# A change to a kernel

A Trainium2 kernel in raw Bass. Each change is traced through the code before it is run; then its result is given, and at the end why.

## The inputs

From the reference program:

~~~python
kernel_name = 'mk_xattn_ffn_d1_seqx_r4_76f07a'
~~~

The reference program's inputs, by name, type and shape:

~~~text
x: float32 [4, 1024, 256]
ctx_1024: float32 [4, 77, 256]
L0_xattn_Wq: float32 [256, 256]
L0_xattn_bq: float32 [256]
L0_xattn_Wk: float32 [256, 16]
L0_xattn_bk: float32 [16]
L0_xattn_Wv: float32 [256, 16]
L0_xattn_bv: float32 [16]
L0_xattn_Wo: float32 [256, 256]
L0_xattn_bo: float32 [256]
L0_ffn_W1: float32 [256, 1024]
L0_ffn_b1: float32 [1024]
L0_ffn_W2: float32 [1024, 256]
L0_ffn_b2: float32 [256]
~~~

## The kernel

This version passes the check below. Parts that the changes do not touch are left out, as marked.

~~~python
import concourse.bass as bass
from concourse import mybir
from contextlib import ExitStack
F32 = mybir.dt.float32
F32R = mybir.dt.float32r
ALU = mybir.AluOpType
ACT = mybir.ActivationFunctionType
AX = mybir.AxisListType
P = 128
NB, SEQ, D = 4, 1024, 256
KEYS = 77
HEADS, DH = 16, 16
FF = 1024
BLK = 512
NT = BLK // P
NBLK = NB * SEQ // BLK
BLK_PER_B = SEQ // BLK
KC = D // P
FC = FF // P
HH = P // DH
HALVES = HEADS // HH
GH = HH // 2
SROW = HH * KEYS
GROW = GH * KEYS
PC = -(-SROW // P)
PW = PC * P
PAIRS = 3
UNITS = HALVES * NT
SCALE = float(DH) ** -0.5
EPS = 1e-5
HI, LO = 0, 1
PASSES = ((HI, HI), (LO, HI), (HI, LO))
def xattn_ffn(nc, x, ctx, Wq, bq, Wk, bk, Wv, bv, Wo, bo, W1, b1, W2, b2, out):
# ... lines 34 to 36 left out
    def sb(name, shape, dt=F32):
        return stack.enter_context(nc.sbuf_tensor(name, shape, dt))
    def sem(name):
        return stack.enter_context(nc.semaphore(name))
    def f(ap):
        return ap.bitcast(F32)
    with stack:
        ident = sb("ident", [P, P])
        wq = sb("wq", [P, 2, KC, D], F32R)
        wo = sb("wo", [P, 2, KC, D], F32R)
        w1 = sb("w1", [P, 2, KC, FF], F32R)
        w2 = sb("w2", [P, 2, FC, D], F32R)
        bq_sb = sb("bq_sb", [P, KC])
        b1_sb = sb("b1_sb", [P, FC])
        bk_sb = sb("bk_sb", [P, 1])
        bo_bc = sb("bo_bc", [P, D])
        b2_bc = sb("b2_bc", [P, D])
        bv_bc = sb("bv_bc", [KEYS, DH])
        eps_sb = sb("eps_sb", [P, 1])
        k_rep = sb("k_rep", [P, 2, NB * KEYS])
        v_rows = sb("v_rows", [P, PC, 2, NB, DH])
        k_mask = sb("k_mask", [P, HH])
        v_mask = sb("v_mask", [P, 2, PAIRS, GH])
        k_cur = sb("k_cur", [P, 2, HH, KEYS], F32R)
        v_cur = sb("v_cur", [P, 2, PAIRS, 2, P], F32R)
        x_sb = sb("x_sb", [P, NT, D])
        xb = sb("xb", [P, NT, D])
        xn = sb("xn", [P, NT, D])
        xnT = sb("xnT", [P, 2, KC, BLK], F32R)
        qT = sb("qT", [P, 2, KC, BLK], F32R)
        s_sub = sb("s_sub", [P, 2, PW])
        e_f = sb("e_f", [P, 2, PW])
        pT = sb("pT", [P, 2, HALVES, PC, BLK], F32R)
# ... lines 70 to 72 left out
        x2 = sb("x2", [P, NT, D])
        x2b = sb("x2b", [P, NT, D])
        xn2 = sb("xn2", [P, NT, D])
# ... lines 76 to 78 left out
        mv = [sb(f"mv{n}", [P, NT, 2]) for n in (1, 2)]
        nmean = [sb(f"nmean{n}", [P, NT]) for n in (1, 2)]
        lnv = [sb(f"lnv{n}", [P, NT]) for n in (1, 2)]
        rstd = [sb(f"rstd{n}", [P, NT]) for n in (1, 2)]
        with ExitStack() as early:
            def tmp(name, shape):
                return early.enter_context(nc.sbuf_tensor(name, shape, F32))
            w1_raw = tmp("w1_raw", [P, KC, FF])
# ... lines 87 to 96 left out
        hT = sb("hT", [P, 2, FC, BLK], F32R)
        sel = x2b[0:KEYS, :, :].rearrange("k t d -> k (t d)")[:, 0:PW]
        s_ps = stack.enter_context(nc.psum_tensor("s_ps", [P, 4, 512], F32))
        t_ps = stack.enter_context(nc.psum_tensor("t_ps", [P, 2, 512], F32))
        g_ps = stack.enter_context(nc.psum_tensor("g_ps", [P, 2, 512], F32))
        t_flat = t_ps[:, :, :].rearrange("p a b -> p (a b)")
        kv_loaded, wk_loaded = sem("kv_loaded"), sem("wk_loaded")
        bias_loaded, wq_loaded, wo_loaded = sem("bias_loaded"), sem("wq_loaded"), sem("wo_loaded")
        w1_loaded, w2_loaded = sem("w1_loaded"), sem("w2_loaded")
        x_loaded, out_stored = sem("x_loaded"), sem("out_stored")
        setup_pool, setup_dve, setup_act, setup_pe = (sem(f"setup_{e}") for e in ("pool", "dve", "act", "pe"))
        w_hi, w_lo = sem("w_hi"), sem("w_lo")
        stats_done = [sem(f"stats{n}_done") for n in (1, 2)]
        aggr_done = [sem(f"aggr{n}_done") for n in (1, 2)]
        nmean_done = [sem(f"nmean{n}_done") for n in (1, 2)]
        lnv_done = [sem(f"lnv{n}_done") for n in (1, 2)]
        rstd_done = [sem(f"rstd{n}_done") for n in (1, 2)]
        xn_done, xn2_done = sem("xn_done"), sem("xn2_done")
        xb_done, x2b_done = sem("xb_done"), sem("x2b_done")
        xnT_ps, xnT_hi, xnT_lo = sem("xnT_ps"), sem("xnT_hi"), sem("xnT_lo")
        q_ps, q_hi, q_lo = sem("q_ps"), sem("q_hi"), sem("q_lo")
        k_ready, v_ready = sem("k_ready"), sem("v_ready")
# ... lines 119 to 122 left out
        o_ps, x2_done = sem("o_ps"), sem("x2_done")
        x2nT_ps, x2nT_hi, x2nT_lo = sem("x2nT_ps"), sem("x2nT_hi"), sem("x2nT_lo")
        h_ps, h_hi, hf_done, h_lo = sem("h_ps"), sem("h_hi"), sem("hf_done"), sem("h_lo")
# ... lines 126 to 131 left out
        pieces = w1_pieces + w2_pieces
        assert len(pieces) == UNITS
        def group_part(g):
            a = (g % 2) * 64
            return slice(a, a + 64), slice(64 - a, 128 - a)
        @block.sync
        def _(eng):
            eng.dma_start(x_sb[:, :, :], x_blk[0]).then_inc(x_loaded, 16)
            eng.dma_start(wq_raw[:, :, :], Wq.rearrange("(c p) n -> p c n", p=P)).then_inc(wq_loaded, 16)
            eng.dma_start(wo_raw[:, :, :], Wo.rearrange("(c p) n -> p c n", p=P)).then_inc(wo_loaded, 16)
            eng.dma_start(w1_raw[:, :, :], W1.rearrange("(c p) n -> p c n", p=P)).then_inc(w1_loaded, 16)
            eng.dma_start(w2_raw[:, :, :], W2.rearrange("(c p) n -> p c n", p=P)).then_inc(w2_loaded, 16)
            def load_next(i):
                eng.wait_ge(xb_done, i + 1)
                eng.dma_start(x_sb[:, :, :], x_blk[i + 1]).then_inc(x_loaded, 16)
            def store(i):
# ... lines 148 to 161 left out
        def _(eng):
# ... lines 163 to 176 left out
            def queries():
                for m in range(KC):
                    mm3(s_ps[:, m, :], lambda a, c: wq[:, a, c, m * P:(m + 1) * P],
                        lambda b, c: xnT[:, b, c, :], range(KC)).then_inc(q_ps, 1)
            def scores(u):
                hf, t = divmod(u, NT)
                for j in range(2):
                    last = mm3(s_ps[:, 2 * (u % 2) + j, 0:GROW],
                               lambda a, c: qT[:, a, hf, t * P:(t + 1) * P],
                               lambda b, c: k_cur[:, b, j * GH:(j + 1) * GH, :].rearrange("p h k -> p (h k)"),
                               [0])
                last.then_inc(score_ps, 1)
            def ffn_in(k):
                mm3(g_ps[:, k % 2, :], lambda a, c: w1[:, a, c, k * P:(k + 1) * P],
                    lambda b, c: x2nT[:, b, c, :], range(KC)).then_inc(h_ps, 1)
            def ffn_out(tp):
                for t in (2 * tp, 2 * tp + 1):
                    last = mm3(g_ps[:, tp, (t % 2) * D:(t % 2 + 1) * D],
                               lambda a, k: hT[:, a, k, t * P:(t + 1) * P],
                               lambda b, k: w2[:, b, k, :], range(FC))
                last.then_inc(y_ps, 1)
            def step(i, ffn, more):
# ... lines 199 to 225 left out
                    eng.wait_ge(h_lo, 8 * i)
                    ffn_out(0)
                if not ffn:
                    eng.wait_ge(w_lo, 1)
                if more:
                    eng.wait_ge(xnT_lo, 2 * (i + 2))
                eng.wait_ge(att_lo, 2 * (i + 1))
# ... lines 233 to 242 left out
                eng.wait_ge(xn2_done, 4 * (i + 1))
                transpose_rows(xn2, x2nT_ps)
                if more:
                    eng.wait_ge(q_lo, 2 * (i + 2))
                    eng.wait_ge(k_ready, i + 2)
                    scores(0)
                    scores(1)
# ... lines 250 to 267 left out
            last.then_inc(setup_pe, 1)
            eng.wait_ge(xn_done, 4)
            transpose_rows(xn, xnT_ps)
            eng.wait_ge(setup_dve, 5)
            eng.wait_ge(setup_pool, 4)
            for c in range(PC):
                last = nc.tensor.matmul(g_ps[:, c // 4, (c % 4) * P:(c % 4 + 1) * P],
                                        sel[:, c * P:(c + 1) * P],
                                        v_all[:, :, :, :].rearrange("k a b d -> k (a b d)"),
                                        start=True, stop=True)
            last.then_inc(setup_pe, 1)
            eng.wait_ge(xnT_lo, 2)
            eng.wait_ge(w_lo, 2)
            queries()
            eng.wait_ge(q_lo, 2)
            eng.wait_ge(k_ready, 1)
            scores(0)
            scores(1)
# ... lines 286 to 292 left out
                if k >= 2:
                    eng.wait_ge(hf_done, 8 * (NBLK - 1) + k - 1)
                ffn_in(k)
            eng.wait_ge(h_lo, 8 * NBLK)
            ffn_out(0)
            ffn_out(1)
        @block.scalar
        def _(eng):
            eng.dma_start(ctx_sb[:, :, :], ctx.rearrange("b k d -> k b d")).then_inc(kv_loaded, 16)
            eng.dma_start(wk_raw[:, :, :], Wk.rearrange("(c p) n -> p c n", p=P)).then_inc(wk_loaded, 16)
            eng.dma_start(wv_sb[:, :, :], Wv.rearrange("(c p) n -> p c n", p=P)).then_inc(wk_loaded, 16)
            for h in range(HH):
                eng.dma_start(bk_sb[h * DH:(h + 1) * DH, :], bk.rearrange("(d a) -> d a", a=1)).then_inc(bias_loaded, 16)
            eng.dma_start(bq_sb[:, :], bq.rearrange("(m p) -> p m", p=P), allow_slow_non_contiguous=True).then_inc(bias_loaded, 16)
            eng.dma_start(b1_sb[:, :], b1.rearrange("(m p) -> p m", p=P), allow_slow_non_contiguous=True).then_inc(bias_loaded, 16)
            eng.dma_start(bv_bc[:, :], bv.partition_broadcast(KEYS)).then_inc(bias_loaded, 16)
            eng.dma_start(bo_bc[:, :], bo.partition_broadcast(P)).then_inc(bias_loaded, 16)
            eng.dma_start(b2_bc[:, :], b2.partition_broadcast(P)).then_inc(bias_loaded, 16)
            def inv_std(n, i):
                eng.wait_ge(nmean_done[n], i + 1)
                nc.scalar.activation(lnv[n][:, :], mv[n][:, :, 1], ACT.Ln, bias=eps_sb[:, :]).then_inc(lnv_done[n], 1)
                eng.wait_ge(lnv_done[n], i + 1)
                nc.scalar.activation(rstd[n][:, :], lnv[n][:, :], ACT.Exp, scale=-0.5).then_inc(rstd_done[n], 1)
# ... lines 316 to 318 left out
                    nc.scalar.activation(dst[:, HI, c, :], t_ps[:, c, :], ACT.Copy).then_inc(done, 1)
            def query_high(i, m):
                eng.wait_ge(q_ps, 2 * i + m + 1)
                nc.scalar.activation(qT[:, HI, m, :], s_ps[:, m, :], ACT.Identity,
                                     bias=bq_sb[:, m:m + 1]).then_inc(q_hi, 1)
            def hidden(i, k):
                eng.wait_ge(h_ps, 8 * i + k + 1)
                nc.scalar.activation(hT[:, HI, k, :], g_ps[:, k % 2, :], ACT.Relu,
# ... lines 327 to 331 left out
            def step(i, ffn, more):
# ... lines 333 to 345 left out
                        raw, high, _, loaded = pieces[k]
                        eng.wait_ge(loaded, 16)
                        nc.scalar.activation(high, raw, ACT.Copy).then_inc(w_hi, 1)
                for g in range(4):
                    num, den = group_part(g)
                    hf = g // 2
                    if g == 1 and more:
                        inv_std(0, i + 1)
                    eng.wait_ge(pv_ps, 4 * i + g + 1)
                    nc.scalar.activation(att[num, hf, :], s_ps[den, g, :], ACT.Ln).then_inc(log_done, 1)
                    eng.wait_ge(log_done, 4 * i + g + 1)
# ... lines 357 to 369 left out
            def att_high(i, hf):
                eng.wait_ge(att_done, 4 * i + 2 * hf + 2)
                nc.scalar.activation(attT[:, HI, hf, :], att[:, hf, :], ACT.Copy).then_inc(att_hi, 1)
            eng.preload_act_table_set("natural_log_exp_and_others")
            eng.wait_ge(setup_pe, 1)
            nc.scalar.activation(ctxT[:, :, :], s_ps[:, 0:KC, 0:NB * KEYS], ACT.Copy).then_inc(setup_act, 1)
            eng.wait_ge(setup_dve, 2)
            inv_std(0, 0)
            eng.wait_ge(bias_loaded, 16 * (HH + 5))
            eng.wait_ge(setup_pe, 2)
            nc.scalar.activation(k_rep[:, HI, :].bitcast(F32R), s_ps[:, 2, 0:NB * KEYS], ACT.Identity,
                                 bias=bk_sb[:, :]).then_inc(setup_act, 1)
            rows_high(xnT, xnT_ps, xnT_hi, 0)
            for raw, high, loaded in ((wo_raw, wo, wo_loaded), (wq_raw, wq, wq_loaded)):
                eng.wait_ge(loaded, 16)
                nc.scalar.activation(high[:, HI, :, :], raw[:, :, :], ACT.Copy).then_inc(w_hi, 1)
            query_high(0, 0)
            query_high(0, 1)
            step(0, False, True)
            step(1, True, True)
            with eng.Fori(2, NBLK - 1) as i:
                step(i, True, True)
            step(NBLK - 1, True, False)
# ... lines 393 to 395 left out
        def _(eng):
            def stats(n, src, i, tiles):
                for t in tiles:
                    nc.vector.bn_stats(st[n][:, t, :], src[:, t, :]).then_inc(stats_done[n], 1)
            def moments(n, i):
                for t in range(NT):
                    nc.vector.bn_aggr(mv[n][:, t, :], st[n][:, t, :]).then_inc(aggr_done[n], 1)
                eng.wait_ge(aggr_done[n], 4 * (i + 1))
                nc.vector.tensor_scalar(nmean[n][:, :], mv[n][:, :, 0], -1.0, None, ALU.mult).then_inc(nmean_done[n], 1)
            def rows_low(dst, high_done, done, i):
                for c in range(KC):
                    eng.wait_ge(high_done, 2 * i + c + 1)
                    nc.vector.tensor_tensor(dst[:, LO, c, :], t_ps[:, c, :], f(dst[:, HI, c, :]),
                                            ALU.subtract).then_inc(done, 1)
            def query_low(i, m):
                eng.wait_ge(q_hi, 2 * i + m + 1)
                nc.vector.scalar_tensor_tensor(qT[:, LO, m, :], s_ps[:, m, :], bq_sb[:, m:m + 1],
                                               f(qT[:, HI, m, :]), ALU.add, ALU.subtract).then_inc(q_lo, 1)
            def prob_low(i, k):
                hf, t = divmod(k, NT)
                eng.wait_ge(e_done, 8 * i + k + 1)
# ... lines 417 to 419 left out
            def att_low(i, hf):
                eng.wait_ge(att_hi, 2 * i + hf + 1)
                nc.vector.tensor_tensor(attT[:, LO, hf, :], att[:, hf, :], f(attT[:, HI, hf, :]),
                                        ALU.subtract).then_inc(att_lo, 1)
            def result(i, tp):
                eng.wait_ge(y_ps, 2 * i + tp + 1)
                nc.vector.tensor_tensor(x2b[:, 2 * tp:2 * tp + 2, :],
                                        g_ps[:, tp, :].rearrange("p (t d) -> p t d", d=D),
                                        x2b[:, 2 * tp:2 * tp + 2, :], ALU.add).then_inc(out_done, 1)
            def step(i, ffn, more):
                for k in range(UNITS):
                    eng.wait_ge(score_ps, 8 * i + k + 1)
                    s = s_ps[:, 2 * (k % 2):2 * (k % 2) + 2, 0:GROW].rearrange("p j (h k) -> p j h k", k=KEYS)
                    m = smax[:, k % 2, :].rearrange("p (j h) -> p j h", j=2)
                    nc.vector.tensor_reduce(m, s, AX.X, ALU.max).then_inc(max_done, 1)
                    if k >= 2:
                        prob_low(i, k - 2)
                        eng.wait_ge(subT_ps, 8 * i + k - 1)
                    eng.wait_ge(max_done, 8 * i + k + 1)
                    nc.vector.tensor_tensor(s_sub[:, k % 2, 0:SROW].rearrange("p (j h k) -> p j h k", j=2, k=KEYS),
                                            s, m.unsqueeze(3).broadcast_to([P, 2, GH, KEYS]),
                                            ALU.subtract).then_inc(sub_done, 1)
                    if not ffn:
                        raw, high, low, _ = pieces[k]
                        eng.wait_ge(w_hi, 2 + k + 1)
                        nc.vector.tensor_tensor(low, raw, f(high), ALU.subtract).then_inc(w_lo, 1)
                prob_low(i, UNITS - 2)
                prob_low(i, UNITS - 1)
                if more:
                    eng.wait_ge(x_loaded, 16 * (i + 2))
                    stats(0, x_sb, i + 1, range(NT))
                    eng.wait_ge(stats_done[0], 4 * (i + 2))
                for g in range(4):
                    num, _ = group_part(g)
                    if g == 1 and more:
                        moments(0, i + 1)
                    eng.wait_ge(inv_done, 4 * i + g + 1)
                    nc.vector.tensor_tensor(att[num, g // 2, :], s_ps[num, g, :], att[num, g // 2, :],
                                            ALU.mult).then_inc(att_done, 1)
# ... lines 459 to 477 left out
                moments(1, i)
                if more:
                    query_low(i + 1, 1)
                if ffn:
                    result(i - 1, 1)
                rows_low(x2nT, x2nT_hi, x2nT_lo, i)
            nc.vector.memset(eps_sb[:, :], EPS)
# ... lines 485 to 489 left out
            stats(0, x_sb, 0, range(NT))
            eng.wait_ge(stats_done[0], 4)
            moments(0, 0)
            eng.wait_ge(bias_loaded, 16 * (HH + 5))
            eng.wait_ge(setup_pe, 3)
            nc.vector.tensor_tensor(v_f[:, :, :], s_ps[0:KEYS, 3, 0:NB * DH].rearrange("k (b d) -> k b d", d=DH),
                                    bv_bc[:, :].unsqueeze(1).broadcast_to([KEYS, NB, DH]), ALU.add).then_inc(setup_dve, 1)
# ... lines 497 to 501 left out
            eng.wait_ge(setup_act, 2)
            nc.vector.scalar_tensor_tensor(k_rep[:, LO, :].bitcast(F32R), s_ps[:, 2, 0:NB * KEYS], bk_sb[:, :],
                                           k_rep[:, HI, :], ALU.add, ALU.subtract).then_inc(setup_dve, 1)
            rows_low(xnT, xnT_hi, xnT_lo, 0)
            for n, (raw, w) in enumerate(((wo_raw, wo), (wq_raw, wq))):
                eng.wait_ge(w_hi, n + 1)
                nc.vector.tensor_tensor(w[:, LO, :, :], raw[:, :, :], f(w[:, HI, :, :]),
                                        ALU.subtract).then_inc(w_lo, 1)
            eng.wait_ge(setup_pe, 4)
            nc.vector.tensor_copy(v_rows[:, 0:4, :, :, :].rearrange("p c a b d -> p (c a b d)"),
                                  g_ps[:, 0, :])
            nc.vector.tensor_copy(v_rows[:, 4, :, :, :].rearrange("p a b d -> p (a b d)"),
                                  g_ps[:, 1, 0:P]).then_inc(setup_dve, 1)
            query_low(0, 0)
            query_low(0, 1)
            step(0, False, True)
            step(1, True, True)
            with eng.Fori(2, NBLK - 1) as i:
                step(i, True, True)
            step(NBLK - 1, True, False)
            result(NBLK - 1, 0)
            result(NBLK - 1, 1)
        @block.gpsimd
        def _(eng):
            def normed(n, dst, src, done):
                for t in range(NT):
                    nc.gpsimd.tensor_scalar(dst[:, t, :], src[:, t, :], nmean[n][:, t:t + 1],
                                            rstd[n][:, t:t + 1], ALU.add, ALU.mult).then_inc(done, 1)
            def plus_row(dst, src, row):
                return nc.gpsimd.tensor_tensor(dst[:, :, :], src[:, :, :],
                                               row[:, :].unsqueeze(1).broadcast_to([P, NT, D]), ALU.add)
            def keys(i):
                b = i // BLK_PER_B
                for a in (HI, LO):
                    last = nc.gpsimd.tensor_tensor(
                        k_cur[:, a, :, :], k_rep[:, a, bass.ds(b * KEYS, KEYS)].unsqueeze(1).broadcast_to([P, HH, KEYS]),
                        k_mask[:, :].unsqueeze(2).broadcast_to([P, HH, KEYS]), ALU.mult)
                last.then_inc(k_ready, 1)
            def values(i, groups):
                b = i // BLK_PER_B
                for gg in groups:
                    num, _ = group_part(gg)
                    for a in (HI, LO):
                        last = nc.gpsimd.tensor_tensor(
                            v_cur[:, gg, :, a, num].rearrange("p j (h d) -> p j h d", d=DH),
                            v_rows[:, 2 * gg:2 * gg + PAIRS, a, bass.ds(b, 1), :].broadcast_to([P, PAIRS, GH, DH]),
                            v_mask[:, gg, :, :].unsqueeze(3).broadcast_to([P, PAIRS, GH, DH]), ALU.mult)
                if 1 in groups:
                    last.then_inc(v_ready, 1)
            def hidden_low(i, k):
                eng.wait_ge(hf_done, 8 * i + k + 1)
                nc.gpsimd.tensor_tensor(hT[:, LO, k, :], h_f[:, k % 2, :], f(hT[:, HI, k, :]),
                                        ALU.subtract).then_inc(h_lo, 1)
# ... lines 555 to 557 left out
            def step(i, ffn, more, stored):
                if ffn:
                    if stored:
                        eng.wait_ge(out_stored, 32 * (i - 1))
                    x2_plus_bias(i - 1)
                    for k in range(FC):
                        hidden_low(i - 1, k)
                if more:
                    eng.wait_ge(rstd_done[0], i + 2)
                    eng.wait_ge(score_ps, 8 * (i + 1))
                    keys(i + 1)
                    normed(0, xn, x_sb, xn_done)
                    eng.wait_ge(pv_ps, 4 * (i + 1))
                    values(i + 1, [0])
                eng.wait_ge(rstd_done[1], i + 1)
                if more:
                    values(i + 1, [1])
                normed(1, xn2, x2, xn2_done)
                if more:
                    plus_row(xb, x_sb, bo_bc).then_inc(xb_done, 1)
            nc.gpsimd.memset(ident[:, :], 0.0).then_inc(setup_pool, 1)
            eng.wait_ge(setup_pool, 1)
# ... lines 580 to 582 left out
            eng.wait_ge(setup_pool, 2)
            nc.gpsimd.tensor_copy(sel[:, 0:SROW].rearrange("k (h j) -> k h j", j=KEYS),
                                  ident[0:KEYS, 0:KEYS].unsqueeze(1).broadcast_to([KEYS, HH, KEYS])).then_inc(setup_pool, 1)
            nc.gpsimd.memset(k_mask[:, :], 1.0)
            nc.gpsimd.memset(v_mask[:, :, :, :], 1.0).then_inc(setup_pool, 1)
            eng.wait_ge(setup_pool, 4)
            nc.gpsimd.affine_select(out=k_mask[:, :], in_=k_mask[:, :], compare_op=ALU.is_ge, fill=0.0,
                                    base=0, pattern=[[-DH, HH]], channel_multiplier=1).then_inc(setup_pool, 1)
            row = [[2 * P - GROW, 2], [P, PAIRS], [-KEYS, GH]]
            nc.gpsimd.affine_select(out=v_mask[:, :, :, :], in_=v_mask[:, :, :, :], compare_op=ALU.is_ge, fill=0.0,
                                    base=0, pattern=row, channel_multiplier=1).then_inc(setup_pool, 1)
            eng.wait_ge(setup_pool, 6)
            nc.gpsimd.affine_select(out=k_mask[:, :], in_=k_mask[:, :], compare_op=ALU.is_ge, fill=0.0,
                                    base=DH - 1, pattern=[[DH, HH]], channel_multiplier=-1).then_inc(setup_pool, 1)
            nc.gpsimd.affine_select(out=v_mask[:, :, :, :], in_=v_mask[:, :, :, :], compare_op=ALU.is_ge, fill=0.0,
                                    base=KEYS - 1, pattern=[[-s, n] for s, n in row],
                                    channel_multiplier=-1).then_inc(setup_pool, 1)
            eng.wait_ge(setup_pool, 8)
            for gg in range(2):
                _, den = group_part(gg)
                for a in (HI, LO):
                    dst = v_cur[:, gg, :, a, den].rearrange("p j (h d) -> p j h d", d=DH)
                    mask = v_mask[:, gg, :, :].unsqueeze(3).broadcast_to([P, PAIRS, GH, DH])
                    nc.gpsimd.tensor_scalar(dst, mask, 1.0 if a == HI else 0.0, 0.0, ALU.mult, ALU.add)
            eng.wait_ge(rstd_done[0], 1)
            normed(0, xn, x_sb, xn_done)
            eng.wait_ge(setup_dve, 6)
            keys(0)
            eng.wait_ge(bias_loaded, 16 * (HH + 5))
            plus_row(xb, x_sb, bo_bc).then_inc(xb_done, 1)
            eng.wait_ge(setup_dve, 7)
            values(0, [0, 1])
            step(0, False, True, False)
            step(1, True, True, False)
            with eng.Fori(2, NBLK - 1) as i:
                step(i, True, True, True)
            step(NBLK - 1, True, False, True)
# ... lines 620 to 623 left out
_INS = ["x", "ctx_1024", "L0_xattn_Wq", "L0_xattn_bq", "L0_xattn_Wk", "L0_xattn_bk", "L0_xattn_Wv",
        "L0_xattn_bv", "L0_xattn_Wo", "L0_xattn_bo", "L0_ffn_W1", "L0_ffn_b1", "L0_ffn_W2", "L0_ffn_b2"]
def kernel(**inputs):
# ... lines 627 to 632 left out
    for name in _INS:
        a = _np.ascontiguousarray(inputs[name])
        arrays[f"in_{name}_dram"] = a
        args.append(nc.dram_tensor(f"in_{name}_dram", a.shape, _mybir.dt.from_np(a.dtype), kind="ExternalInput").ap())
    out = nc.dram_tensor("out_dram", (NB, SEQ, D), F32, kind="ExternalOutput").ap()
# ... lines 638 to 641 left out
~~~

## The check

Each version is built for the chip and then run in the instruction-level simulator with its race detector on. The run must end, and the outputs must be finite and agree with the reference within bounds. A version can fail by a data race, a semaphore race, a deadlock, NaN or inf, wrong values, a read of memory that it has not written, or a refusal by the build. The simulator fills memory that was never written with NaN and refuses most reads of bytes that still belong to an earlier tile.

## Change 1, to the kernel above

~~~diff
--- before.py
+++ after.py
@@ -21,6 +21,8 @@
 HALVES = HEADS // HH
 GH = HH // 2
 SROW = HH * KEYS
+GROUPS = HEADS // GH
+GD = GH * DH
 GROW = GH * KEYS
 PC = -(-SROW // P)
 PW = PC * P
@@ -46,7 +48,7 @@
         wo = sb("wo", [P, 2, KC, D], F32R)
         w1 = sb("w1", [P, 2, KC, FF], F32R)
         w2 = sb("w2", [P, 2, FC, D], F32R)
-        bq_sb = sb("bq_sb", [P, KC])
+        bq_sb = sb("bq_sb", [GD, GROUPS])
         b1_sb = sb("b1_sb", [P, FC])
         bk_sb = sb("bk_sb", [P, 1])
         bo_bc = sb("bo_bc", [P, D])
@@ -55,15 +57,16 @@
         eps_sb = sb("eps_sb", [P, 1])
         k_rep = sb("k_rep", [P, 2, NB * KEYS])
         v_rows = sb("v_rows", [P, PC, 2, NB, DH])
-        k_mask = sb("k_mask", [P, HH])
+        p_mask = sb("p_mask", [P, HH])
+        k_mask = sb("k_mask", [P, GH])
         v_mask = sb("v_mask", [P, 2, PAIRS, GH])
-        k_cur = sb("k_cur", [P, 2, HH, KEYS], F32R)
+        k_cur = sb("k_cur", [P, 2, GH, KEYS], F32R)
         v_cur = sb("v_cur", [P, 2, PAIRS, 2, P], F32R)
         x_sb = sb("x_sb", [P, NT, D])
         xb = sb("xb", [P, NT, D])
         xn = sb("xn", [P, NT, D])
         xnT = sb("xnT", [P, 2, KC, BLK], F32R)
-        qT = sb("qT", [P, 2, KC, BLK], F32R)
+        qT = sb("qT", [P, GROUPS, BLK], F32R)
         s_sub = sb("s_sub", [P, 2, PW])
         e_f = sb("e_f", [P, 2, PW])
         pT = sb("pT", [P, 2, HALVES, PC, BLK], F32R)
@@ -80,6 +83,10 @@
         nmean = [sb(f"nmean{n}", [P, NT]) for n in (1, 2)]
         lnv = [sb(f"lnv{n}", [P, NT]) for n in (1, 2)]
         rstd = [sb(f"rstd{n}", [P, NT]) for n in (1, 2)]
+        y2 = [sb(f"y2_{n}", [P, NT]) for n in (1, 2)]
+        vy2 = [sb(f"vy2_{n}", [P, NT]) for n in (1, 2)]
+        corr = [sb(f"corr{n}", [P, NT]) for n in (1, 2)]
+        istd = [sb(f"istd{n}", [P, NT]) for n in (1, 2)]
         with ExitStack() as early:
             def tmp(name, shape):
                 return early.enter_context(nc.sbuf_tensor(name, shape, F32))
@@ -101,7 +108,8 @@
         g_ps = stack.enter_context(nc.psum_tensor("g_ps", [P, 2, 512], F32))
         t_flat = t_ps[:, :, :].rearrange("p a b -> p (a b)")
         kv_loaded, wk_loaded = sem("kv_loaded"), sem("wk_loaded")
-        bias_loaded, wq_loaded, wo_loaded = sem("bias_loaded"), sem("wq_loaded"), sem("wo_loaded")
+        kv_bias_loaded, bias_loaded, ffn_bias_loaded = sem("kv_bias_loaded"), sem("bias_loaded"), sem("ffn_bias_loaded")
+        wq_loaded, wo_loaded = sem("wq_loaded"), sem("wo_loaded")
         w1_loaded, w2_loaded = sem("w1_loaded"), sem("w2_loaded")
         x_loaded, out_stored = sem("x_loaded"), sem("out_stored")
         setup_pool, setup_dve, setup_act, setup_pe = (sem(f"setup_{e}") for e in ("pool", "dve", "act", "pe"))
@@ -111,6 +119,7 @@
         nmean_done = [sem(f"nmean{n}_done") for n in (1, 2)]
         lnv_done = [sem(f"lnv{n}_done") for n in (1, 2)]
         rstd_done = [sem(f"rstd{n}_done") for n in (1, 2)]
+        refined = [sem(f"refined{n}") for n in (1, 2)]
         xn_done, xn2_done = sem("xn_done"), sem("xn2_done")
         xb_done, x2b_done = sem("xb_done"), sem("x2b_done")
         xnT_ps, xnT_hi, xnT_lo = sem("xnT_ps"), sem("xnT_hi"), sem("xnT_lo")
@@ -138,9 +147,16 @@
         def _(eng):
             eng.dma_start(x_sb[:, :, :], x_blk[0]).then_inc(x_loaded, 16)
             eng.dma_start(wq_raw[:, :, :], Wq.rearrange("(c p) n -> p c n", p=P)).then_inc(wq_loaded, 16)
+            for h in range(HH):
+                eng.dma_start(bk_sb[h * DH:(h + 1) * DH, :], bk.rearrange("(d a) -> d a", a=1)).then_inc(kv_bias_loaded, 16)
+            eng.dma_start(bv_bc[:, :], bv.partition_broadcast(KEYS)).then_inc(kv_bias_loaded, 16)
+            eng.dma_start(bq_sb[:, :], bq.rearrange("(g p) -> p g", p=GD), allow_slow_non_contiguous=True).then_inc(bias_loaded, 16)
+            eng.dma_start(bo_bc[:, :], bo.partition_broadcast(P)).then_inc(bias_loaded, 16)
             eng.dma_start(wo_raw[:, :, :], Wo.rearrange("(c p) n -> p c n", p=P)).then_inc(wo_loaded, 16)
             eng.dma_start(w1_raw[:, :, :], W1.rearrange("(c p) n -> p c n", p=P)).then_inc(w1_loaded, 16)
             eng.dma_start(w2_raw[:, :, :], W2.rearrange("(c p) n -> p c n", p=P)).then_inc(w2_loaded, 16)
+            eng.dma_start(b1_sb[:, :], b1.rearrange("(m p) -> p m", p=P), allow_slow_non_contiguous=True).then_inc(ffn_bias_loaded, 16)
+            eng.dma_start(b2_bc[:, :], b2.partition_broadcast(P)).then_inc(ffn_bias_loaded, 16)
             def load_next(i):
                 eng.wait_ge(xb_done, i + 1)
                 eng.dma_start(x_sb[:, :, :], x_blk[i + 1]).then_inc(x_loaded, 16)
@@ -181,18 +197,23 @@
             def scores(u):
                 hf, t = divmod(u, NT)
                 for j in range(2):
-                    last = mm3(s_ps[:, 2 * (u % 2) + j, 0:GROW],
-                               lambda a, c: qT[:, a, hf, t * P:(t + 1) * P],
-                               lambda b, c: k_cur[:, b, j * GH:(j + 1) * GH, :].rearrange("p h k -> p (h k)"),
-                               [0])
+                    for a in (HI, LO):
+                        last = nc.tensor.matmul(s_ps[:, 2 * (u % 2) + j, 0:GROW],
+                                                qT[:, 2 * hf + j, t * P:(t + 1) * P],
+                                                k_cur[:, a, :, :].rearrange("p h k -> p (h k)"),
+                                                start=(a == HI), stop=(a == LO))
                 last.then_inc(score_ps, 1)
             def ffn_in(k):
                 mm3(g_ps[:, k % 2, :], lambda a, c: w1[:, a, c, k * P:(k + 1) * P],
                     lambda b, c: x2nT[:, b, c, :], range(KC)).then_inc(h_ps, 1)
-            def ffn_out(tp):
+            def ffn_out(tp, waits=None):
+                def hidden_rows(a, k, t):
+                    if waits is not None and t == 2 * tp and a == HI:
+                        eng.wait_ge(h_lo, waits + k + 1)
+                    return hT[:, a, k, t * P:(t + 1) * P]
                 for t in (2 * tp, 2 * tp + 1):
                     last = mm3(g_ps[:, tp, (t % 2) * D:(t % 2 + 1) * D],
-                               lambda a, k: hT[:, a, k, t * P:(t + 1) * P],
+                               lambda a, k: hidden_rows(a, k, t),
                                lambda b, k: w2[:, b, k, :], range(FC))
                 last.then_inc(y_ps, 1)
             def step(i, ffn, more):
@@ -226,7 +247,7 @@
                     eng.wait_ge(h_lo, 8 * i)
                     ffn_out(0)
                 if not ffn:
-                    eng.wait_ge(w_lo, 1)
+                    eng.wait_ge(w_lo, 2)
                 if more:
                     eng.wait_ge(xnT_lo, 2 * (i + 2))
                 eng.wait_ge(att_lo, 2 * (i + 1))
@@ -243,7 +264,7 @@
                 eng.wait_ge(xn2_done, 4 * (i + 1))
                 transpose_rows(xn2, x2nT_ps)
                 if more:
-                    eng.wait_ge(q_lo, 2 * (i + 2))
+                    eng.wait_ge(q_lo, GROUPS * (i + 2))
                     eng.wait_ge(k_ready, i + 2)
                     scores(0)
                     scores(1)
@@ -268,6 +289,9 @@
             last.then_inc(setup_pe, 1)
             eng.wait_ge(xn_done, 4)
             transpose_rows(xn, xnT_ps)
+            eng.wait_ge(xnT_lo, 2)
+            eng.wait_ge(w_lo, 1)
+            queries()
             eng.wait_ge(setup_dve, 5)
             eng.wait_ge(setup_pool, 4)
             for c in range(PC):
@@ -276,10 +300,7 @@
                                         v_all[:, :, :, :].rearrange("k a b d -> k (a b d)"),
                                         start=True, stop=True)
             last.then_inc(setup_pe, 1)
-            eng.wait_ge(xnT_lo, 2)
-            eng.wait_ge(w_lo, 2)
-            queries()
-            eng.wait_ge(q_lo, 2)
+            eng.wait_ge(q_lo, GROUPS)
             eng.wait_ge(k_ready, 1)
             scores(0)
             scores(1)
@@ -293,21 +314,14 @@
                 if k >= 2:
                     eng.wait_ge(hf_done, 8 * (NBLK - 1) + k - 1)
                 ffn_in(k)
-            eng.wait_ge(h_lo, 8 * NBLK)
-            ffn_out(0)
+            ffn_out(0, 8 * (NBLK - 1))
             ffn_out(1)
         @block.scalar
         def _(eng):
             eng.dma_start(ctx_sb[:, :, :], ctx.rearrange("b k d -> k b d")).then_inc(kv_loaded, 16)
             eng.dma_start(wk_raw[:, :, :], Wk.rearrange("(c p) n -> p c n", p=P)).then_inc(wk_loaded, 16)
             eng.dma_start(wv_sb[:, :, :], Wv.rearrange("(c p) n -> p c n", p=P)).then_inc(wk_loaded, 16)
-            for h in range(HH):
-                eng.dma_start(bk_sb[h * DH:(h + 1) * DH, :], bk.rearrange("(d a) -> d a", a=1)).then_inc(bias_loaded, 16)
-            eng.dma_start(bq_sb[:, :], bq.rearrange("(m p) -> p m", p=P), allow_slow_non_contiguous=True).then_inc(bias_loaded, 16)
-            eng.dma_start(b1_sb[:, :], b1.rearrange("(m p) -> p m", p=P), allow_slow_non_contiguous=True).then_inc(bias_loaded, 16)
-            eng.dma_start(bv_bc[:, :], bv.partition_broadcast(KEYS)).then_inc(bias_loaded, 16)
-            eng.dma_start(bo_bc[:, :], bo.partition_broadcast(P)).then_inc(bias_loaded, 16)
-            eng.dma_start(b2_bc[:, :], b2.partition_broadcast(P)).then_inc(bias_loaded, 16)
+            eng.preload_act_table_set("natural_log_exp_and_others")
             def inv_std(n, i):
                 eng.wait_ge(nmean_done[n], i + 1)
                 nc.scalar.activation(lnv[n][:, :], mv[n][:, :, 1], ACT.Ln, bias=eps_sb[:, :]).then_inc(lnv_done[n], 1)
@@ -319,8 +333,9 @@
                     nc.scalar.activation(dst[:, HI, c, :], t_ps[:, c, :], ACT.Copy).then_inc(done, 1)
             def query_high(i, m):
                 eng.wait_ge(q_ps, 2 * i + m + 1)
-                nc.scalar.activation(qT[:, HI, m, :], s_ps[:, m, :], ACT.Identity,
-                                     bias=bq_sb[:, m:m + 1]).then_inc(q_hi, 1)
+                for j in range(2):
+                    nc.scalar.activation(qT[0:GD, 2 * m + j, :], s_ps[j * GD:(j + 1) * GD, m, :], ACT.Identity,
+                                         bias=bq_sb[:, 2 * m + j:2 * m + j + 1]).then_inc(q_hi, 1)
             def hidden(i, k):
                 eng.wait_ge(h_ps, 8 * i + k + 1)
                 nc.scalar.activation(hT[:, HI, k, :], g_ps[:, k % 2, :], ACT.Relu,
@@ -346,11 +361,11 @@
                         raw, high, _, loaded = pieces[k]
                         eng.wait_ge(loaded, 16)
                         nc.scalar.activation(high, raw, ACT.Copy).then_inc(w_hi, 1)
+                if more:
+                    inv_std(0, i + 1)
                 for g in range(4):
                     num, den = group_part(g)
                     hf = g // 2
-                    if g == 1 and more:
-                        inv_std(0, i + 1)
                     eng.wait_ge(pv_ps, 4 * i + g + 1)
                     nc.scalar.activation(att[num, hf, :], s_ps[den, g, :], ACT.Ln).then_inc(log_done, 1)
                     eng.wait_ge(log_done, 4 * i + g + 1)
@@ -370,22 +385,24 @@
             def att_high(i, hf):
                 eng.wait_ge(att_done, 4 * i + 2 * hf + 2)
                 nc.scalar.activation(attT[:, HI, hf, :], att[:, hf, :], ACT.Copy).then_inc(att_hi, 1)
-            eng.preload_act_table_set("natural_log_exp_and_others")
             eng.wait_ge(setup_pe, 1)
             nc.scalar.activation(ctxT[:, :, :], s_ps[:, 0:KC, 0:NB * KEYS], ACT.Copy).then_inc(setup_act, 1)
             eng.wait_ge(setup_dve, 2)
             inv_std(0, 0)
-            eng.wait_ge(bias_loaded, 16 * (HH + 5))
+            eng.wait_ge(kv_bias_loaded, 16 * (HH + 1))
             eng.wait_ge(setup_pe, 2)
             nc.scalar.activation(k_rep[:, HI, :].bitcast(F32R), s_ps[:, 2, 0:NB * KEYS], ACT.Identity,
                                  bias=bk_sb[:, :]).then_inc(setup_act, 1)
+            eng.wait_ge(wq_loaded, 16)
+            nc.scalar.activation(wq[:, HI, :, :], wq_raw[:, :, :], ACT.Copy).then_inc(w_hi, 1)
             rows_high(xnT, xnT_ps, xnT_hi, 0)
-            for raw, high, loaded in ((wo_raw, wo, wo_loaded), (wq_raw, wq, wq_loaded)):
-                eng.wait_ge(loaded, 16)
-                nc.scalar.activation(high[:, HI, :, :], raw[:, :, :], ACT.Copy).then_inc(w_hi, 1)
+            eng.wait_ge(wo_loaded, 16)
+            nc.scalar.activation(wo[:, HI, :, :], wo_raw[:, :, :], ACT.Copy).then_inc(w_hi, 1)
+            eng.wait_ge(bias_loaded, 32)
             query_high(0, 0)
             query_high(0, 1)
             step(0, False, True)
+            eng.wait_ge(ffn_bias_loaded, 32)
             step(1, True, True)
             with eng.Fori(2, NBLK - 1) as i:
                 step(i, True, True)
@@ -402,15 +419,32 @@
                     nc.vector.bn_aggr(mv[n][:, t, :], st[n][:, t, :]).then_inc(aggr_done[n], 1)
                 eng.wait_ge(aggr_done[n], 4 * (i + 1))
                 nc.vector.tensor_scalar(nmean[n][:, :], mv[n][:, :, 0], -1.0, None, ALU.mult).then_inc(nmean_done[n], 1)
+            def normed(n, dst, src, done, i):
+                eng.wait_ge(rstd_done[n], i + 1)
+                nc.vector.tensor_tensor(y2[n][:, :], rstd[n][:, :], rstd[n][:, :], ALU.mult).then_inc(refined[n], 1)
+                eng.wait_ge(refined[n], 4 * i + 1)
+                nc.vector.scalar_tensor_tensor(vy2[n][:, :], mv[n][:, :, 1], EPS, y2[n][:, :],
+                                               ALU.add, ALU.mult).then_inc(refined[n], 1)
+                eng.wait_ge(refined[n], 4 * i + 2)
+                nc.vector.tensor_scalar(corr[n][:, :], vy2[n][:, :], -0.5, 1.5, ALU.mult, ALU.add).then_inc(refined[n], 1)
+                eng.wait_ge(refined[n], 4 * i + 3)
+                nc.vector.tensor_tensor(istd[n][:, :], rstd[n][:, :], corr[n][:, :], ALU.mult).then_inc(refined[n], 1)
+                eng.wait_ge(refined[n], 4 * i + 4)
+                for t in range(NT):
+                    nc.vector.tensor_scalar(dst[:, t, :], src[:, t, :], nmean[n][:, t:t + 1],
+                                            istd[n][:, t:t + 1], ALU.add, ALU.mult).then_inc(done, 1)
             def rows_low(dst, high_done, done, i):
                 for c in range(KC):
                     eng.wait_ge(high_done, 2 * i + c + 1)
                     nc.vector.tensor_tensor(dst[:, LO, c, :], t_ps[:, c, :], f(dst[:, HI, c, :]),
                                             ALU.subtract).then_inc(done, 1)
             def query_low(i, m):
-                eng.wait_ge(q_hi, 2 * i + m + 1)
-                nc.vector.scalar_tensor_tensor(qT[:, LO, m, :], s_ps[:, m, :], bq_sb[:, m:m + 1],
-                                               f(qT[:, HI, m, :]), ALU.add, ALU.subtract).then_inc(q_lo, 1)
+                for j in range(2):
+                    g = 2 * m + j
+                    eng.wait_ge(q_hi, GROUPS * i + g + 1)
+                    nc.vector.scalar_tensor_tensor(qT[GD:P, g, :], s_ps[j * GD:(j + 1) * GD, m, :],
+                                                   bq_sb[:, g:g + 1], f(qT[0:GD, g, :]),
+                                                   ALU.add, ALU.subtract).then_inc(q_lo, 1)
             def prob_low(i, k):
                 hf, t = divmod(k, NT)
                 eng.wait_ge(e_done, 8 * i + k + 1)
@@ -426,12 +460,18 @@
                 nc.vector.tensor_tensor(x2b[:, 2 * tp:2 * tp + 2, :],
                                         g_ps[:, tp, :].rearrange("p (t d) -> p t d", d=D),
                                         x2b[:, 2 * tp:2 * tp + 2, :], ALU.add).then_inc(out_done, 1)
+            def weight_low(k):
+                raw, high, low, _ = pieces[k]
+                eng.wait_ge(w_hi, 2 + k + 1)
+                nc.vector.tensor_tensor(low, raw, f(high), ALU.subtract).then_inc(w_lo, 1)
             def step(i, ffn, more):
                 for k in range(UNITS):
                     eng.wait_ge(score_ps, 8 * i + k + 1)
                     s = s_ps[:, 2 * (k % 2):2 * (k % 2) + 2, 0:GROW].rearrange("p j (h k) -> p j h k", k=KEYS)
                     m = smax[:, k % 2, :].rearrange("p (j h) -> p j h", j=2)
                     nc.vector.tensor_reduce(m, s, AX.X, ALU.max).then_inc(max_done, 1)
+                    if more and k == 6:
+                        eng.wait_ge(stats_done[0], 4 * (i + 2))
                     if k >= 2:
                         prob_low(i, k - 2)
                         eng.wait_ge(subT_ps, 8 * i + k - 1)
@@ -439,20 +479,22 @@
                     nc.vector.tensor_tensor(s_sub[:, k % 2, 0:SROW].rearrange("p (j h k) -> p j h k", j=2, k=KEYS),
                                             s, m.unsqueeze(3).broadcast_to([P, 2, GH, KEYS]),
                                             ALU.subtract).then_inc(sub_done, 1)
-                    if not ffn:
-                        raw, high, low, _ = pieces[k]
-                        eng.wait_ge(w_hi, 2 + k + 1)
-                        nc.vector.tensor_tensor(low, raw, f(high), ALU.subtract).then_inc(w_lo, 1)
+                    if more and 2 <= k < 2 + NT:
+                        if k == 2:
+                            eng.wait_ge(x_loaded, 16 * (i + 2))
+                        stats(0, x_sb, i + 1, [k - 2])
+                    if more and k == 6:
+                        moments(0, i + 1)
+                    if not ffn and k >= 1:
+                        weight_low(k - 1)
                 prob_low(i, UNITS - 2)
                 prob_low(i, UNITS - 1)
-                if more:
-                    eng.wait_ge(x_loaded, 16 * (i + 2))
-                    stats(0, x_sb, i + 1, range(NT))
-                    eng.wait_ge(stats_done[0], 4 * (i + 2))
+                if not ffn:
+                    weight_low(UNITS - 1)
+                if more:
+                    normed(0, xn, x_sb, xn_done, i + 1)
                 for g in range(4):
                     num, _ = group_part(g)
-                    if g == 1 and more:
-                        moments(0, i + 1)
                     eng.wait_ge(inv_done, 4 * i + g + 1)
                     nc.vector.tensor_tensor(att[num, g // 2, :], s_ps[num, g, :], att[num, g // 2, :],
                                             ALU.mult).then_inc(att_done, 1)
@@ -478,6 +520,7 @@
                 moments(1, i)
                 if more:
                     query_low(i + 1, 1)
+                normed(1, xn2, x2, xn2_done, i)
                 if ffn:
                     result(i - 1, 1)
                 rows_low(x2nT, x2nT_hi, x2nT_lo, i)
@@ -490,7 +533,8 @@
             stats(0, x_sb, 0, range(NT))
             eng.wait_ge(stats_done[0], 4)
             moments(0, 0)
-            eng.wait_ge(bias_loaded, 16 * (HH + 5))
+            normed(0, xn, x_sb, xn_done, 0)
+            eng.wait_ge(kv_bias_loaded, 16 * (HH + 1))
             eng.wait_ge(setup_pe, 3)
             nc.vector.tensor_tensor(v_f[:, :, :], s_ps[0:KEYS, 3, 0:NB * DH].rearrange("k (b d) -> k b d", d=DH),
                                     bv_bc[:, :].unsqueeze(1).broadcast_to([KEYS, NB, DH]), ALU.add).then_inc(setup_dve, 1)
@@ -502,18 +546,21 @@
             eng.wait_ge(setup_act, 2)
             nc.vector.scalar_tensor_tensor(k_rep[:, LO, :].bitcast(F32R), s_ps[:, 2, 0:NB * KEYS], bk_sb[:, :],
                                            k_rep[:, HI, :], ALU.add, ALU.subtract).then_inc(setup_dve, 1)
+            eng.wait_ge(w_hi, 1)
+            nc.vector.tensor_tensor(wq[:, LO, :, :], wq_raw[:, :, :], f(wq[:, HI, :, :]),
+                                    ALU.subtract).then_inc(w_lo, 1)
             rows_low(xnT, xnT_hi, xnT_lo, 0)
-            for n, (raw, w) in enumerate(((wo_raw, wo), (wq_raw, wq))):
-                eng.wait_ge(w_hi, n + 1)
-                nc.vector.tensor_tensor(w[:, LO, :, :], raw[:, :, :], f(w[:, HI, :, :]),
-                                        ALU.subtract).then_inc(w_lo, 1)
+            eng.wait_ge(w_hi, 2)
+            nc.vector.tensor_tensor(wo[:, LO, :, :], wo_raw[:, :, :], f(wo[:, HI, :, :]),
+                                    ALU.subtract).then_inc(w_lo, 1)
+            eng.wait_ge(bias_loaded, 32)
+            query_low(0, 0)
+            query_low(0, 1)
             eng.wait_ge(setup_pe, 4)
             nc.vector.tensor_copy(v_rows[:, 0:4, :, :, :].rearrange("p c a b d -> p (c a b d)"),
                                   g_ps[:, 0, :])
             nc.vector.tensor_copy(v_rows[:, 4, :, :, :].rearrange("p a b d -> p (a b d)"),
                                   g_ps[:, 1, 0:P]).then_inc(setup_dve, 1)
-            query_low(0, 0)
-            query_low(0, 1)
             step(0, False, True)
             step(1, True, True)
             with eng.Fori(2, NBLK - 1) as i:
@@ -523,10 +570,6 @@
             result(NBLK - 1, 1)
         @block.gpsimd
         def _(eng):
-            def normed(n, dst, src, done):
-                for t in range(NT):
-                    nc.gpsimd.tensor_scalar(dst[:, t, :], src[:, t, :], nmean[n][:, t:t + 1],
-                                            rstd[n][:, t:t + 1], ALU.add, ALU.mult).then_inc(done, 1)
             def plus_row(dst, src, row):
                 return nc.gpsimd.tensor_tensor(dst[:, :, :], src[:, :, :],
                                                row[:, :].unsqueeze(1).broadcast_to([P, NT, D]), ALU.add)
@@ -534,20 +577,19 @@
                 b = i // BLK_PER_B
                 for a in (HI, LO):
                     last = nc.gpsimd.tensor_tensor(
-                        k_cur[:, a, :, :], k_rep[:, a, bass.ds(b * KEYS, KEYS)].unsqueeze(1).broadcast_to([P, HH, KEYS]),
-                        k_mask[:, :].unsqueeze(2).broadcast_to([P, HH, KEYS]), ALU.mult)
+                        k_cur[:, a, :, :], k_rep[:, a, bass.ds(b * KEYS, KEYS)].unsqueeze(1).broadcast_to([P, GH, KEYS]),
+                        k_mask[:, :].unsqueeze(2).broadcast_to([P, GH, KEYS]), ALU.mult)
                 last.then_inc(k_ready, 1)
-            def values(i, groups):
+            def values(i):
                 b = i // BLK_PER_B
-                for gg in groups:
+                for gg in range(2):
                     num, _ = group_part(gg)
                     for a in (HI, LO):
                         last = nc.gpsimd.tensor_tensor(
                             v_cur[:, gg, :, a, num].rearrange("p j (h d) -> p j h d", d=DH),
                             v_rows[:, 2 * gg:2 * gg + PAIRS, a, bass.ds(b, 1), :].broadcast_to([P, PAIRS, GH, DH]),
                             v_mask[:, gg, :, :].unsqueeze(3).broadcast_to([P, PAIRS, GH, DH]), ALU.mult)
-                if 1 in groups:
-                    last.then_inc(v_ready, 1)
+                last.then_inc(v_ready, 1)
             def hidden_low(i, k):
                 eng.wait_ge(hf_done, 8 * i + k + 1)
                 nc.gpsimd.tensor_tensor(hT[:, LO, k, :], h_f[:, k % 2, :], f(hT[:, HI, k, :]),
@@ -563,17 +605,12 @@
                     for k in range(FC):
                         hidden_low(i - 1, k)
                 if more:
-                    eng.wait_ge(rstd_done[0], i + 2)
                     eng.wait_ge(score_ps, 8 * (i + 1))
                     keys(i + 1)
-                    normed(0, xn, x_sb, xn_done)
                     eng.wait_ge(pv_ps, 4 * (i + 1))
-                    values(i + 1, [0])
-                eng.wait_ge(rstd_done[1], i + 1)
-                if more:
-                    values(i + 1, [1])
-                normed(1, xn2, x2, xn2_done)
-                if more:
+                    values(i + 1)
+                    eng.wait_ge(x2_done, 2 * (i + 1))
+                    eng.wait_ge(xn_done, 4 * (i + 2))
                     plus_row(xb, x_sb, bo_bc).then_inc(xb_done, 1)
             nc.gpsimd.memset(ident[:, :], 0.0).then_inc(setup_pool, 1)
             eng.wait_ge(setup_pool, 1)
@@ -583,36 +620,38 @@
             eng.wait_ge(setup_pool, 2)
             nc.gpsimd.tensor_copy(sel[:, 0:SROW].rearrange("k (h j) -> k h j", j=KEYS),
                                   ident[0:KEYS, 0:KEYS].unsqueeze(1).broadcast_to([KEYS, HH, KEYS])).then_inc(setup_pool, 1)
-            nc.gpsimd.memset(k_mask[:, :], 1.0)
+            nc.gpsimd.memset(p_mask[:, :], 1.0)
             nc.gpsimd.memset(v_mask[:, :, :, :], 1.0).then_inc(setup_pool, 1)
             eng.wait_ge(setup_pool, 4)
-            nc.gpsimd.affine_select(out=k_mask[:, :], in_=k_mask[:, :], compare_op=ALU.is_ge, fill=0.0,
+            nc.gpsimd.affine_select(out=p_mask[:, :], in_=p_mask[:, :], compare_op=ALU.is_ge, fill=0.0,
                                     base=0, pattern=[[-DH, HH]], channel_multiplier=1).then_inc(setup_pool, 1)
             row = [[2 * P - GROW, 2], [P, PAIRS], [-KEYS, GH]]
             nc.gpsimd.affine_select(out=v_mask[:, :, :, :], in_=v_mask[:, :, :, :], compare_op=ALU.is_ge, fill=0.0,
                                     base=0, pattern=row, channel_multiplier=1).then_inc(setup_pool, 1)
             eng.wait_ge(setup_pool, 6)
-            nc.gpsimd.affine_select(out=k_mask[:, :], in_=k_mask[:, :], compare_op=ALU.is_ge, fill=0.0,
+            nc.gpsimd.affine_select(out=p_mask[:, :], in_=p_mask[:, :], compare_op=ALU.is_ge, fill=0.0,
                                     base=DH - 1, pattern=[[DH, HH]], channel_multiplier=-1).then_inc(setup_pool, 1)
             nc.gpsimd.affine_select(out=v_mask[:, :, :, :], in_=v_mask[:, :, :, :], compare_op=ALU.is_ge, fill=0.0,
                                     base=KEYS - 1, pattern=[[-s, n] for s, n in row],
                                     channel_multiplier=-1).then_inc(setup_pool, 1)
             eng.wait_ge(setup_pool, 8)
+            nc.gpsimd.tensor_tensor(k_mask[:, :], p_mask[:, 0:GH], p_mask[:, GH:HH], ALU.add).then_inc(setup_pool, 1)
             for gg in range(2):
                 _, den = group_part(gg)
                 for a in (HI, LO):
                     dst = v_cur[:, gg, :, a, den].rearrange("p j (h d) -> p j h d", d=DH)
                     mask = v_mask[:, gg, :, :].unsqueeze(3).broadcast_to([P, PAIRS, GH, DH])
                     nc.gpsimd.tensor_scalar(dst, mask, 1.0 if a == HI else 0.0, 0.0, ALU.mult, ALU.add)
-            eng.wait_ge(rstd_done[0], 1)
-            normed(0, xn, x_sb, xn_done)
+            eng.wait_ge(setup_pool, 9)
             eng.wait_ge(setup_dve, 6)
             keys(0)
-            eng.wait_ge(bias_loaded, 16 * (HH + 5))
+            eng.wait_ge(bias_loaded, 32)
+            eng.wait_ge(x_loaded, 16)
             plus_row(xb, x_sb, bo_bc).then_inc(xb_done, 1)
             eng.wait_ge(setup_dve, 7)
-            values(0, [0, 1])
+            values(0)
             step(0, False, True, False)
+            eng.wait_ge(ffn_bias_loaded, 32)
             step(1, True, True, False)
             with eng.Fori(2, NBLK - 1) as i:
                 step(i, True, True, True)
~~~

### Trace

1. The hunks, in diff order.
- `GROUPS` = 4, `GD` = 64.
- `bq_sb` becomes [64, 4], `k_mask` [128, 4], `k_cur` [128, 2, 4, 77], `qT` [128, 4, 512]. New: `p_mask`, `y2`, `vy2`, `corr`, `istd`.
- `bias_loaded` splits into three semaphores. `refined[n]` is new.
- The bias DMAs move from the scalar queue to sync.
- `scores`: two matmuls per bank. `ffn_out` gains per-chunk `h_lo` waits.
- PE waits: `w_lo` 2, `q_lo` `GROUPS * (i + 2)`. `queries()` moves ahead of the `sel` matmuls. The tail drops `h_lo` 64.
- ACT: `query_high` makes two activations, `inv_std(0, i + 1)` moves up, and `wq` goes before `wo`.
- DVE: `normed` arrives with a Newton step. `query_low` is split. `stats` and `moments` move into the `k` loop. `weight_low` lags by one.
- GpSimd: loses `normed` and both `rstd_done` waits, gains waits on `x2_done`, `xn_done` and `x_loaded`, and builds `k_mask` from `p_mask`.

2. Left out in part: `hidden`, `kernel`, `mm3`, `prob_low`, `rows_high`, the `step` bodies, `store`, `transpose_rows`, `x2_plus_bias`.

3. Do the scores still compute q·k? For group g = 2m+j, `qT[0:GD, g]` gets rows 64j to 64j+63 of `s_ps[:, m]` plus `bq[64g + p]`. `qT[GD:P, g]` gets the remainder. The `bk_sb` loop repeats 16 values over 128 partitions, as the layout of `k_rep` does. `k_mask[p, h]` = `p_mask[p, h] + p_mask[p, 4 + h]` is 1 for p in 16h..16h+15 and in 64+16h..64+16h+15. The contraction gives (qhi + qlo)·k for head h, and HI plus LO accumulate with `start=(a == HI)`. With u = 5: hf = 1, t = 1, banks 2 and 3, groups 2 and 3, heads 8 to 15, the same order as before. The output is 308 columns, within a bank. The arithmetic holds.

4. Are the new query operands legal? `query_low` with j = 1 reads `s_ps[64:128, m]` from PSUM, and `bq_sb[:, g]` and `qT[0:64, g]` from SBUF, both at partition 0. The Trainium skill, VectorE: DVE Perf Modes, says the compiler compares the start partitions of the SBUF inputs, pointer scalar included. Those agree, and only one tensor input is in PSUM. The activation with j = 1 has its input at 64 and its bias and output at 0. Whether that is refused, the Trainium skill does not say. The passing line `activation(att[num...], s_ps[den...], ACT.Ln)` shifts partitions but has no bias, so this stays a residual build risk.

5. Semaphore counts. `kv_bias_loaded`: 8 + 1 DMAs = 144 = `16 * (HH + 1)`. `bias_loaded` and `ffn_bias_loaded` each have two DMAs and are waited at 32, the full count. `q_hi` and `q_lo` rise by 4 per block. PE waits 4 in setup, 8 at i = 0 and 32 at i = 6, where blocks 0 to 7 give 32. `refined[0]` for block 7 waits 29 to 32. `setup_pool` reaches 9 on the `k_mask` add, waited before `keys(0)`. All match.

6. Does a left-out wait on `q_hi` or `q_lo` keep the old factor 2? The diff covers the whole file and changes only the printed ones. An unchanged one would be weaker and not block. None is printed.

7. Is the setup order free of cycles? PE waits `xn_done` 4, which DVE gives after `rstd_done[0]` 1. ACT runs `inv_std(0, 0)` after `setup_pe` 1 and `setup_dve` 2, both earlier. PE then waits `xnT_lo` 2 and `w_lo` 1. DVE gives these after `setup_pe` 3, `setup_act` 2 and `w_hi` 1, none of which needs `queries()`. `query_low(0, ·)` now precedes `setup_pe` 4, and `queries()` precedes the `sel` matmuls, so the two agree. `queries()` overwrites `s_ps` banks 0 and 1. The `ctxT` copy sits earlier on ACT than the `wq` copy, and the `k_rep` line's bank 2 input is complete by `setup_pe` 2. `w_lo` 1 now marks `wq`, 2 marks `wo`, so PE's `w_lo` 2 is the right count.

8. `weight_low(k - 1)` waits `w_hi` k + 2, which ACT gives in unit k − 1. `weight_low(7)` follows the loop and waits 10. The `w_lo` total is still 10.

9. Is there a cycle through `x_loaded` at k = 2? DVE step i waits `16 * (i + 2)`, which needs `load_next(i)` and so `xb_done` i + 1. For i = 0 that comes from setup. For i = 3 it comes from GpSimd step 2, after `x2_done` 6 and `xn_done` 16, both from DVE step 2. The placement of `load_next` against `store` on sync is left out. In ACT, `inv_std(0, i + 1)` waits `nmean_done` i + 2, given at DVE k = 6. DVE `normed` follows `prob_low(i, 7)` and precedes the `inv_done` waits, as `inv_std` precedes ACT's g loop. No printed cycle forms.

10. Who guards `x_sb` against the next load? In steps, `plus_row` waits `xn_done` `4 * (i + 2)`, so `normed` has finished reading before `xb_done` rises. In setup the `rstd_done[0]` wait and `normed` are gone from GpSimd. `plus_row` waits `setup_dve` 6, `bias_loaded` and `x_loaded`. The sixth `setup_dve` increment is the `k_rep` LO line, since PE waits 5 for `v_all` and 7 is `v_rows`. That line follows `normed(0, xn, x_sb, xn_done, 0)` on DVE and waits `setup_act` 2. The PE wait on `xn_done` 4 comes after `setup_pe` 3, so this edge rests on the DVE queue: the Trainium skill, PSUM — Partial Sum Buffer, calls it strict FIFO, and the increment fires on completion of a later instruction.

11. `xb` overwrite: `plus_row` formerly followed `rstd_done[1]`. It now waits `x2_done` `2 * (i + 1)`. The increments of `x2_done` are left out. PE fills two banks of two tiles each in the similar `ffn_out`, which fits 2 per block, but the count cannot be confirmed.

12. `xn` overwrite by DVE in step i: PE transposed block i before `xnT_hi`, which DVE waited on in `rows_low`. `xn2` closes through `rows_low(x2nT, ...)` of step i − 1. `moments(0, i + 1)` rewrites `mv[0]` and `nmean[0]`. ACT's read of `mv[0]` ended before `rstd_done`, which `normed` waited on. ACT rewrites `rstd[0]` only after `nmean_done`, which DVE raises after its earlier reads. At k = 6, `stats_done[0]` `4 * (i + 2)` counts the four `stats` of k = 2 to 5. The `nmean` read in `normed` is behind `rstd_done`, which is behind `nmean_done`.

13. The Newton step is y·(1.5 − 0.5·(v + eps)·y²), which is correct. Each link waits on `refined`.

14. Tail: `ffn_out(0, 56)` waits `h_lo` 57 + k when the HI operand of chunk k is fetched for t = 0. `h_lo` follows `hf_done` and the read of `hT` HI. This holds if `mm3` fetches HI for a chunk before LO, which is the order of `PASSES`. The remaining risk is `g_ps` bank 0: k = 0 starts at `h_lo` 57, while `ffn_in(6)` writes bank 0 and `ffn_in(7)` writes bank 1. PE waited `hf_done` `56 + k - 1` before `ffn_in(k)`, at most 62 for k = 7, which covers chunks 0 to 5. Chunk 6 needs `hf_done` 63.

15. Following it: after `ffn_in(7)`, the first `ffn_out(0)` matmul writes `g_ps[:, 0, 0:256]` with only `h_lo` 57 and `hf_done` 62 known. `hidden(7, 6)` reads `g_ps[:, 0, :]` on ACT after `h_ps` 63. The removed `eng.wait_ge(h_lo, 8 * NBLK)` ordered that read before the write. The first fetch for t = 0 is (HI, k = 0), so `h_lo` 63 arrives only after earlier matmuls have issued, unless `mm3` gathered all operands first. No printed line orders the write after the read.

16. Forecast. Counts, shapes and waits close through the loop. The tail leaves PE's write to `g_ps` bank 0 unordered against ACT's read of chunk 6, on every schedule. A refusal of the biased activation would come first but has no stated rule behind it. A data race in PSUM is expected.

Verdict before the run: it fails with a data race (chance of passing: 7 in 100).

### Result

The version failed with a data race.

~~~text
PsumBankConflict: PSUM bank conflict (core 0): Activation READ(g_ps) and the earlier PE WRITE(g_ps) both use PSUM bank 6, partitions 0-31, and nothing orders them: the earlier instruction is PE instruction #2372 and engine Activation is only synchronized with PE instructions through #2353.
Prior Instruction I-1478 :  PE Matmult wait:S[h_lo]>=61 out=[dt.float32@g_ps_set:[[1024, 128], [1, 256]]] in=[dt.float32r@w2_set+1024:[[4096, 128], [1, 256]], dt.float32r@hT_set+2048:[[8192, 128], [1, 128]]] start_tensor_calc=False stop_tensor_calc=False tile_size=(128, 128) tile_position=(0, 0) 
Current Instruction I-2075 : ACT Activation wait:S[h_ps]>=63 out=[dt.float32r@hT_set+3072:[[8192, 128], [1, 512]]] in=[dt.float32@g_ps_set:[[1024, 128], [1, 512]], dt.float32@b1_sb_set+6:[[8, 128], [1, 1]], 1, 0] func=ActivationFunctionType.Relu  update:S[h_hi]++1
~~~

## Trying a fix

Step 15 found it: the matmul waiting `h_lo` 61 is tail `ffn_out(0, ...)`, chunk 4; the Activation waiting `h_ps` 63 is chunk 6's read of `g_ps` bank 0. PE needs `hf_done` 63 once before its first write; per-chunk `h_lo` waits can stay.

~~~diff
--- before.py
+++ after.py
@@ -315,4 +315,5 @@
                     eng.wait_ge(hf_done, 8 * (NBLK - 1) + k - 1)
                 ffn_in(k)
+            eng.wait_ge(hf_done, 8 * (NBLK - 1) + FC - 1)
             ffn_out(0, 8 * (NBLK - 1))
             ffn_out(1)
~~~

`hf_done` 63 completes the rule that `ffn_in(k)` already follows: chunk 6 has left bank 0 before PE writes it again. Bank 1 is covered by `h_lo` 64, reached before `ffn_out(1)`. No cycle is expected, since `ffn_in(7)` is already issued and the final hidden chunks need nothing from `ffn_out`. The main risk is the left-out body of `hidden`, or a later fault in the tail that this one hid. Chance of passing: 90 in 100.

The patched version passed the check.

The run confirms that one wait for `hf_done` 63 closes the reported pair and that the tail still ends; the patched version was not run on a chip. The patch cures the fault. It gives up starting the first tail matmuls before chunk 6 has left bank 0, but keeps the per-chunk `h_lo` waits. Restoring the removed wait for `h_lo` 64 would also mend it, at the price of that part of the change.

## Why change 1 failed

The deciding rule comes from the Trainium skill, PSUM — Partial Sum Buffer: two engines on one bank and quadrant at once raise a collision error and can return wrong data. Before the change, `eng.wait_ge(h_lo, 8 * NBLK)` kept the bank free as well as the operands ready. Without it the two instructions could collide on a chip, and chunk 6 could also be overwritten before it is read.

The trace in hindsight. Steps 14 and 15 decided it, and they hold. One count in step 1 is off: GpSimd loses three `rstd_done` waits, two in `step` and one in setup, where the step says both. The message settles two doubts. The `h_lo` wait sits on a single matmul, so `mm3` does not gather all operands first. The biased, partition-shifted activation of step 4 was accepted by the build, since the program ran. Steps 6, 9, 11 and 14 rested in part on left-out lines, and step 10 on VectorE queue order. The patched version keeps the lines they concern and passed the simulator.

To carry over. When one wait for all chunks before an accumulation is replaced by per-chunk waits on its inputs, check whether the old wait also kept the output PSUM bank free. List which later chunks still sit unread in that bank when the first matmul issues.
